# A change to a kernel

A Trainium2 kernel in Tile. Each change is traced through the code before it is run; then its result is given, and at the end why.

## The inputs

The reference program's inputs, by name, type and shape:

~~~text
x: float32 [3327, 256]
adj: float32 [3327, 3327]
L0_gnn_W: float32 [256, 256]
L0_gnn_b: float32 [256]
L0_ffn_Wg: float32 [8, 256]
L0_ffn_bg: float32 [8]
L0_ffn_W1: float32 [8, 1024, 256]
L0_ffn_b1: float32 [8, 1024]
L0_ffn_W2: float32 [8, 256, 1024]
L0_ffn_b2: float32 [8, 256]
L1_gnn_W_proj: float32 [256, 256]
L1_gnn_b_proj: float32 [256]
L1_gnn_W_gcn: float32 [256, 256]
L1_gnn_b_gcn: float32 [256]
L1_ffn_router_w: float32 [8, 256]
L1_ffn_w1: float32 [8, 256, 256]
L1_ffn_b1: float32 [8, 256]
L1_ffn_w2: float32 [8, 256, 256]
L1_ffn_b2: float32 [8, 256]
~~~

## The kernel

This version passes the check below. Parts that the changes do not touch are left out, as marked.

~~~python
from contextlib import ExitStack, nullcontext
from types import SimpleNamespace
import concourse.bass as bass
import concourse.tile as tile
from concourse import mybir
from concourse._compat import with_exitstack
from concourse.bass import ds, ts
from concourse.masks import make_identity
F32 = mybir.dt.float32
BF16 = mybir.dt.bfloat16
I32 = mybir.dt.int32
AF = mybir.ActivationFunctionType
ALU = mybir.AluOpType
AX = mybir.AxisListType
PSUM = bass.MemoryType.PSUM
SP = mybir.EngineType.SP
PE = mybir.EngineType.PE
DVE = mybir.EngineType.DVE
N = 3327
P = 128
NT = 26
NP = NT * P
D = 256
DC = D // P
E = 8
H = 1024
PW = 256
NPAN = NP // PW
NCHUNK = 2
CJ = NT // NCHUNK
RING = 6
PIECE = CJ * PW
TOPK = 700
GROUP = 32
TINY = 1e-30
EPS = 1e-5
K = 2
SB = 256
SG = SB // P
AWAY = 4 * SB
PAIRS_MAX = K * NP // SB
SINGLES = E
WT, ID = D, D + 1
RW = D + 2
SPARE = K * NP
EARLY_PANS = 8, 9
EARLY = 8
LATE_PAIRS = PAIRS_MAX - EARLY
LATE = LATE_PAIRS + SINGLES
YROWS = SPARE + (LATE + E) * SB
FIXED = (4, 6)
def late_order(fixed, spread):
    gap = LATE_PAIRS // fixed if spread else LATE_PAIRS + 1
    order = []
    for q in range(LATE_PAIRS):
        order.append(q)
        if (q + 1) % gap == 0 and (q + 1) // gap <= fixed:
            order.append(LATE_PAIRS + (q + 1) // gap - 1)
    return order + [q for q in range(LATE_PAIRS, LATE) if q not in order]
BEHIND, LAST_BEHIND = 5, 11
BEGUN, FIRST_TILES, MORE_TILES = 12, 14, 22
WARM = 54
TIERS = 3
PLAN_ROOM = {
# ... lines 65 to 67 left out
HALF = CJ * P
PARTS = [(0, 4), (4, 3), (7, 3), (10, 3)]
SIDE = 2
UNITS = (
# ... lines 72 to 74 left out
BLK = {"wide": 2048, "xT": 512, "narrow": 512, "xT_arms": 512}
# ... lines 76 to 89 left out
def places_of(loads, ends, free):
    at = {}
    for i, q in enumerate(loads):
        at[q] = free[i] if i < RING else at[ends[i - RING]]
    return at, [at[q] for q in ends[len(loads) - RING :]]
LOADS, ENDS = zip(*(piece_orders(u, side) for u, side in zip(UNITS, (SIDE, 0))))
AT0, BLOCKS0 = places_of(LOADS[0], ENDS[0], list(range(RING)))
AT1, BLOCKS1 = places_of(LOADS[1], ENDS[1], [BLOCKS0[i] for i in (4, 5, 0, 1, 2, 3)])
FOURS = [(t, min(4, NT - t)) for t in range(0, NT, 4)]
# ... lines 99 to 123 left out
):
    nc = tc.nc
    const = ctx.enter_context(tc.tile_pool(name="const", bufs=1))
    state = ctx.enter_context(tc.tile_pool(name="state", bufs=1))
    work = ctx.enter_context(tc.tile_pool(name="work", bufs=3))
    dram = ctx.enter_context(tc.tile_pool(name="dram", bufs=1, space=bass.MemoryType.DRAM))
    psh = ctx.enter_context(tc.tile_pool(name="psh", bufs=2, space=PSUM))
    psy = ctx.enter_context(tc.tile_pool(name="psy", bufs=4, space=PSUM))
    pst = ctx.enter_context(tc.tile_pool(name="pst", bufs=2, space=PSUM))
    x = state.tile([P, NT, D], F32, name="x")
    s = state.tile([P, NT, D], F32, name="s")
    ring = [state.tile([P, PIECE], F32, name=f"ring{i}") for i in range(RING)]
    pad = state.tile([P, 4 * HALF], F32, name="pad")
    cum = state.tile([P, NT + 1, E], BF16, name="cum")
    piece_at = dict(AT0)
    def piece(pan, k):
        return ring[piece_at[pan, k]].rearrange("p (c w) -> p c w", w=PW)
# ... lines 141 to 147 left out
    def blk(name, n):
        at = blk_places[name][blk_at[name] % len(blk_places[name])]
        blk_at[name] += 1
        return pad[:, at : at + n]
    proj_sb = const.tile([P, DC, D], F32, name="proj_sb")
    gates = []
    def turn_gate(w):
        g = dram.tile([E, D], F32, name=f"gate{len(gates)}")
        with nc.allow_non_contiguous_dma("a few thousand elements"):
            d = nc.sync.dma_start(out=g.rearrange("e d -> d e"), in_=w)
        gates.append(g)
        return d
    def load_tokens(t, n):
        nc.sync.dma_start(out=x[:, t : t + n, :], in_=x_in[:, t : t + n, :])
    def load_slice(pan, t, n):
        nc.sync.dma_start(out=piece(pan, 0)[:, t : t + n, :], in_=adjT[pan, 0, :, t : t + n, :])
# ... lines 164 to 172 left out
    ones_sq = const.tile([P, P], BF16, name="ones_sq")
    nc.gpsimd.memset(ones_sq, 1.0)
    warm = psy.tile([P, P], F32, name="ps_warm", tag="py")
    for _ in range(WARM):
        nc.tensor.matmul(warm, lhsT=ones_sq, rhs=ones_sq, start=True, stop=True)
    ident = const.tile([P, P], F32, name="ident")
    make_identity(nc, ident)
    ones = const.tile([P, 1], F32, name="ones")
    nc.gpsimd.memset(ones, 1.0)
    before = const.tile([P, P], BF16, name="before")
# ... lines 183 to 192 left out
    lower = const.tile([P, E, E], F32, name="lower")
    nc.gpsimd.memset(lower, 0.0)
    upto = const.tile([P, E, E], F32, name="upto")
# ... lines 196 to 200 left out
    which = const.tile([P, K, E], F32, name="which")
    for k in range(K):
        nc.gpsimd.memset(which[:, k, :], float(k))
    count_i = work.tile([P, LATE_PAIRS], I32, name="wide_i", bufs=1)
    nc.gpsimd.iota(count_i, pattern=[[1, LATE_PAIRS]], base=0, channel_multiplier=0)
    blocks = const.tile([P, LATE_PAIRS], F32, name="blocks")
    nc.gpsimd.tensor_copy(blocks, count_i)
    def counting(name, n, step):
        f = const.tile([P, n], F32, name=name)
        nc.gpsimd.tensor_scalar(f, blocks[:, 0:n], float(step), None, ALU.mult)
        return f
# ... lines 212 to 215 left out
    ids_i = work.tile([P, NT, K], I32, name="wide_i", bufs=1)
    nc.gpsimd.iota(ids_i, pattern=[[K * P, NT], [1, K]], base=0, channel_multiplier=K)
    ids = const.tile([P, NT, K], F32, name="ids")
    nc.gpsimd.tensor_copy(ids, ids_i)
    spare_i = work.tile([P, LATE, SG], I32, name="wide_i", bufs=1)
    nc.gpsimd.iota(spare_i, pattern=[[SB, LATE], [P, SG]], base=SPARE, channel_multiplier=1)
    spare = const.tile([P, LATE, SG], F32, name="spare")
    nc.gpsimd.tensor_copy(spare, spare_i)
    slot_i = work.tile([P, SG], I32, name="wide_i", bufs=1)
    nc.gpsimd.iota(slot_i, pattern=[[P, SG]], base=-AWAY, channel_multiplier=1)
    slot = const.tile([P, SG], F32, name="slot")
    nc.gpsimd.tensor_copy(slot, slot_i)
    early_table = const.tile([P, 2, EARLY], I32, name="early_table")
    done = const.tile([P, E], F32, name="done")
    rows_written, early_rows, outputs, last_product, last_y = [], [], [], [], []
    after = mybir.DependencyInfo(mybir.DependencyClass.Sync, mybir.DependencyReason.DATA)
    def follow(later, earlier):
        for o in earlier:
            tc.add_manual_dep(later.ins, o.ins.name, after, reason="same rows of DRAM")
    def behind(instructions):
        if instructions and any(i is instructions[-1].ins for i in nc.cur_bb.bb.instructions):
            return tc.issue_after(instructions[-1].ins)
        return nullcontext()
    def by_feature(name, w, t=None):
        if t is None:
            t = const.tile([P, DC, w.shape[1]], F32, name=name)
        nc.gpsimd.dma_start(out=t, in_=w.rearrange("(c p) n -> p c n", p=P))
        return t
    def on_all_partitions(name, b):
        t = const.tile([P, b.shape[1]], F32, name=name)
        nc.gpsimd.dma_start(out=t, in_=b.partition_broadcast(P))
        return t
    def plain(name, a):
        t = const.tile(list(a.shape), F32, name=name)
        nc.gpsimd.dma_start(out=t, in_=a)
        return t
    gnn_b_sb = const.tile([P, D], F32, name="gnn_b_sb")
    f0_bg_sb = on_all_partitions("f0_bg_sb", f0_bg[0:1, :])
    gate = state.tile([P, E, D], F32, name="gate")
    def load_gate(g):
        nc.gpsimd.dma_start(
            out=gate.rearrange("p e d -> p (e d)"),
            in_=g.rearrange("e d -> (e d)").unsqueeze(0).partition_broadcast(P),
        )
    last_normalized, last_shift = [], []
    def statistics(t0, n, kept=None):
        mv, guess = kept or (
            work.tile([P, n, 2], F32, name="ln_mv"), work.tile([P, n], I32, name="ln_guess")
        )
        for g in range(n):
            st = work.tile([P, 6], F32, name="ln_st")
            nc.vector.bn_stats(out=st, in_=x[:, t0 + g, :])
            nc.vector.bn_aggr(out=mv[:, g, :], in_=st)
        ve = work.tile([P, n], F32, name="ln_ve")
        nc.vector.tensor_scalar(ve, mv[:, :, 1], EPS, None, ALU.add)
        nw = work.tile([P, n], F32, name="ln_nw")
# ... lines 272 to 275 left out
        for _ in range(3):
# ... lines 277 to 280 left out
    def shifted(mv, rs, n):
        shift = work.tile([P, n], F32, name="ln_shift")
        last_shift[:] = [nc.vector.scalar_tensor_tensor(
            shift, mv[:, :, 0], -1.0, rs, ALU.mult, ALU.mult
        )]
        return shift
    def scaled(out, t, g, rs, shift):
        nc.scalar.activation(
            out, x[:, t, :], AF.Identity, bias=shift[:, g : g + 1], scale=rs[:, g : g + 1]
        )
    def layernorm(t0, n, stats=None, at=0, xn=None):
        mv, rs = stats or statistics(t0, n)
        if xn is None:
            xn = work.tile([P, n, K, RW], F32, name="xn")
        for g in range(n):
            last_normalized[:] = [nc.vector.tensor_scalar(
                xn[:, g, 0, 0:D], x[:, t0 + g, :], mv[:, at + g, 0:1], rs[:, at + g : at + g + 1],
                ALU.subtract, ALU.mult,
            )]
        return xn
    def by_features(xn, n, name="xnT"):
        return turned_tiles([xn[:, g, 0, :] for g in range(n)], name)
    def turned_tiles(tiles, name):
        n = len(tiles)
        xnT = work.tile([P, DC, n * P], F32, name=name, bufs=2)
        pt = pst.tile([P, DC, n * P], F32, name="pt", tag="pt")
        for g in range(n):
            for c in range(DC):
                nc.tensor.transpose(pt[:, c, ts(g, P)], tiles[g][:, ts(c, P)], ident)
        nc.scalar.copy(xnT, pt)
        return xnT
    def node_features(i, lhsT, w_sb):
        ps = psy.tile([P, D], F32, name="ps_s", tag="py")
        for c in range(DC):
            nc.tensor.matmul(
                ps, lhsT=lhsT[:, c, :], rhs=w_sb[:, c, :], start=(c == 0), stop=(c == DC - 1)
            )
        nc.scalar.copy(s[:, i, :], ps)
    def add_relu(x_tile, ps, b_sb):
        t = work.tile([P, D], F32, name="gnn_t", bufs=2)
        nc.vector.tensor_tensor(t, ps, b_sb, ALU.add)
        nc.vector.scalar_tensor_tensor(x_tile, t, 0.0, x_tile, ALU.max, ALU.add)
    def filtered(a):
        nc.vector.scalar_tensor_tensor(a, a, 0.0, a, ALU.max, ALU.mult)
        nc.scalar.activation(a, a, AF.Tanh)
    last_piece, output_loads = [], []
    waiting_pieces = []
    def expect(loads):
        waiting_pieces[:] = loads
    def load_pieces(n, prepare=None, earlier=()):
        for _ in range(min(n, len(waiting_pieces))):
            pan, k = waiting_pieces.pop(0)
            a = piece(pan, k)
            with behind(earlier):
                d = nc.sync.dma_start(out=a, in_=adjT[pan, k])
            last_piece[:] = [d]
            if prepare:
                prepare(pan, k, a)
    def aggregate(b_sb, prepare, after):
        load_pieces(RING - 2 * NCHUNK, prepare)
        for pan in range(NPAN):
            chunks = [piece(pan, k) for k in range(NCHUNK)]
            ps = [psy.tile([P, D], F32, name="ps_g", tag="py") for _ in range(PW // P)]
            for k in range(NCHUNK):
                for it in range(PW // P):
                    for c in range(CJ):
                        j = k * CJ + c
                        nc.tensor.matmul(
                            ps[it],
                            lhsT=chunks[k][:, c, ts(it, P)],
                            rhs=s[:, j, :],
                            start=(j == 0),
                            stop=(j == NT - 1),
                        )
            for it in range(PW // P):
# ... lines 356 to 358 left out
    def half(k, h):
        return s[:, k * CJ : (k + 1) * CJ, ts(h, P)]
    def sum_features():
        b11, b12, b21, b22 = (half(k, h) for k in range(2) for h in range(2))
        t3, t2, t4, t1 = half_sums
        nc.vector.tensor_tensor(t1, b11, b12, ALU.subtract)
        nc.vector.scalar_tensor_tensor(t2, t1, -1.0, b22, ALU.mult, ALU.subtract)
        nc.vector.scalar_tensor_tensor(t4, t2, -1.0, b21, ALU.mult, ALU.subtract)
        nc.vector.tensor_tensor(t3, b22, b12, ALU.subtract)
    def product(ps, b, a, first=True, hooks=()):
        hooks = dict(hooks)
        for c in range(CJ):
            nc.tensor.matmul(
                ps, lhsT=b[:, c, :], rhs=a[:, c, :], start=(first and c == 0),
                stop=(c == CJ - 1), skip_group_check=not first,
            )
            if c in hooks:
                hooks[c]()
    def add_pieces(out, other):
        for lo, n in PARTS:
            part = slice(lo, lo + n)
            nc.vector.tensor_tensor(out[:, part, :], out[:, part, :], other[:, part, :], ALU.add)
    def aggregate_first(b_sb, w, w_sb, begin, count, route, listed, freed):
        sums, waiting, copied, counts = {}, [], [], []
        units = UNITS[0]
        def start(pan):
            sums[pan] = [psy.tile([P, PW], F32, name="ps_g", tag="py") for _ in range(DC)]
        def add(pan, j):
            for c in range(DC):
                nc.tensor.matmul(
                    sums[pan][c],
                    lhsT=s[:, j, ts(c, P)],
                    rhs=piece(pan, j // CJ)[:, j % CJ, :],
                    start=(j == 0),
                    stop=(j == NT - 1),
                )
        def weigh(pan, g, it):
            ps = psh.tile([P, D], F32, name="ps_o", tag="ph")
            for c in range(DC):
                nc.tensor.matmul(
                    ps, lhsT=g[:, c, ts(it, P)], rhs=w_sb[:, c, :], start=(c == 0),
                    stop=(c == DC - 1),
                )
            add_relu(x[:, pan * (PW // P) + it, :], ps, b_sb)
        def finish():
            if not waiting:
                return
            todo = list(waiting)
            waiting.clear()
            if todo[0][0] < NPAN - 1:
                listed()
            for pan, g in todo:
                for it in range(PW // P):
                    weigh(pan, g, it)
            if todo[0][0] == NPAN - 1:
                listed()
            for _ in route([pan for pan, _ in todo]):
                pass
        def finishing():
            todo = [(pan, g, it) for pan, g in waiting for it in range(PW // P)]
            pans = [pan for pan, _ in waiting]
            waiting.clear()
            hooks = {}
            for i, q in enumerate(todo):
                hooks[1 + i * 12 // len(todo)] = lambda q=q: weigh(*q)
            return hooks, pans
        def sums_of():
            return work.tile([P, DC, PW], F32, name="xnT", bufs=2)
        def copy(out, ps):
            copied.append(nc.scalar.copy(out, ps))
        def count_next():
            if counts:
                count(*counts.pop(0), copied)
        def loads(n):
            for _ in range(n):
                counts.extend(waiting_pieces[:1])
                load_pieces(1)
        def free(pan, k):
            if waiting_pieces:
                loads(1)
            else:
                freed(pan, k)
        def rest(pan, first, hooks=(), behind_=BEHIND):
            hooks = dict(hooks)
            for j in range(first, NT):
                add(pan, j)
                if j == first + behind_:
                    finish()
                if j in hooks:
                    hooks[j]()
            g = sums_of()
            for c in range(DC):
                copy(g[:, c, :], sums[pan][c])
            waiting.append((pan, g))
        def pair(p1, p2, ps_x, ps_q, ps_b, ps_z):
            a11, a12, a21, a22 = (piece(pan, k) for pan in (p1, p2) for k in range(NCHUNK))
            b11, b21, b22 = half(0, 0), half(1, 0), half(1, 1)
            t3, t2, t4, t1 = half_sums
            hooks, pans = finishing()
            product(ps_x, b11, a11, hooks=hooks)
            g1, g2 = sums_of(), sums_of()
            copy(g1[:, 0, :], ps_x)
# ... lines 461 to 465 left out
            copy(g2[:, 0, :], ps_q)
            routing = route(pans)
            next(routing)
            add_pieces(a22, a11)
            count_next()
            product(ps_b, b21, a12)
            nc.vector.tensor_tensor(g1[:, 0, :], g1[:, 0, :], ps_b, ALU.add)
            add_pieces(a12, a22)
            next(routing)
            product(ps_z, t1, a21)
            copy(g2[:, 1, :], ps_z)
# ... lines 477 to 488 left out
            )
            for _ in routing:
                pass
            free(p1, 0)
            waiting.extend([(p1, g1), (p2, g2)])
# ... lines 494 to 497 left out
        with tc.issue_after(last_piece[0].ins):
            turn_gate(f0_wgT)
        loads(2)
        with tc.issue_after(last_piece[0].ins):
            turn_gate(f1_rT)
        for pan in range(SIDE):
            start(pan)
        for j in range(0, CJ, 2):
            for pan in range(SIDE):
                for i in range(j, min(j + 2, CJ)):
                    add(pan, i)
        for _ in range(SIDE):
            count_next()
        for pan in range(SIDE):
            free(pan, 0)
        for pan in range(SIDE):
# ... lines 514 to 516 left out
            count_next()
            rest(pan, CJ)
            free(pan, 1)
        for _ in range(NCHUNK * SIDE):
            count_next()
        banks = [psy.tile([P, PW], F32, name="ps_g", tag="py") for _ in range(4)]
        for u in units[SIDE:-1]:
            begin(u[0])
            pair(*u, *banks)
            banks.append(banks.pop(0))
        sums[NPAN - 1] = banks[0:2]
        for _ in range(NCHUNK):
            count_next()
        rest(NPAN - 1, 0, {CJ: layer0.turn_first}, LAST_BEHIND)
        return finish
    def rows_of(a, t0, n):
        return a[t0 * P : (t0 + n) * P, :].rearrange("(n p) d -> p n d", p=P)
    def scores(xns, n, all_n=None):
        sc = work.tile([P, all_n or n, E], F32, name="rt_sc", bufs=2)
        for g in range(n):
            xn = xns[g // 2][:, g % 2, 0, 0:D]
            for e in range(E):
                product = work.tile([P, D], F32, name="rt_product", bufs=1)
                nc.vector.scalar_tensor_tensor(
                    product, xn, 1.0, gate[:, e, :], ALU.mult, ALU.mult,
                    accum_out=sc[:, g, e : e + 1],
                )
        return sc
    def scores_by_product(xnT, n, w_sb, sc=None):
        pg = pst.tile([P, n, E], F32, name="pg", tag="pt")
        for g in range(n):
            for c in range(DC):
                nc.tensor.matmul(
                    pg[:, g, :],
                    lhsT=xnT[:, c, ts(g, P)],
                    rhs=w_sb[:, c, :],
                    start=(c == 0),
                    stop=(c == DC - 1),
                )
        if sc is None:
            sc = work.tile([P, n, E], F32, name="rt_sc", bufs=2)
        nc.vector.tensor_copy(sc, pg)
        return sc
    def top_two(sc, n):
        mine = sc.unsqueeze(3).to_broadcast([P, n, E, E])
        others = sc.unsqueeze(2).to_broadcast([P, n, E, E])
        gt = work.tile([P, n, E, E], F32, name="rt_gt", bufs=1)
        eq = work.tile([P, n, E, E], F32, name="rt_eq", bufs=1)
# ... lines 565 to 570 left out
        rank = work.tile([P, n, E], F32, name="rt_rank", bufs=2)
        nc.vector.tensor_reduce(rank, gt, AX.X, ALU.add)
        both = work.tile([P, n, E], BF16, name="rt_both", bufs=2)
        nc.vector.tensor_scalar(both, rank, float(K), None, ALU.is_lt)
        sel = work.tile([P, n, K, E], F32, name="rt_sel", bufs=2)
# ... lines 576 to 580 left out
        )
        return sel, chosen(sel, sc, n), both
    def chosen(sel, values, n):
        m = work.tile([P, n, K, E], F32, name="rt_m", bufs=2)
        nc.vector.tensor_tensor(
            m, sel, values.unsqueeze(2).to_broadcast([P, n, K, E]), ALU.mult
        )
        v = work.tile([P, n, K], F32, name="rt_v", bufs=2)
        nc.vector.tensor_reduce(v, m, AX.X, ALU.add)
        return v
    def weights(sc, n, bias=None, now=False):
        if bias is not None:
            nc.vector.tensor_tensor(sc, sc, bias.unsqueeze(1).to_broadcast([P, n, E]), ALU.add)
        sel, top, both = top_two(sc, n)
        d = work.tile([P, n], F32, name="rt_d", bufs=2)
        nc.vector.tensor_tensor(d, top[:, :, 1], top[:, :, 0], ALU.subtract)
        if now:
            nc.scalar.activation(d, d, AF.Exp)
            return sel, both, shares(d, n)
        return sel, both, d
    def shares(d, n):
        w = work.tile([P, n, K], F32, name="rt_w", bufs=2)
        nc.vector.tensor_scalar(w[:, :, 0], d, 1.0, None, ALU.add)
        nc.vector.reciprocal(w[:, :, 0], w[:, :, 0])
        nc.vector.tensor_tensor(w[:, :, 1], w[:, :, 0], d, ALU.mult)
        return w
    def normalized(t, n, on_scalar=False):
        stats = statistics(t, n)
        if not on_scalar:
            return [layernorm(t + at, 2, stats, at) for at in range(0, n, 2)]
        shift = shifted(*stats, n)
        xns = [work.tile([P, 2, K, RW], F32, name="xn") for _ in range(0, n, 2)]
        for g in range(n):
            scaled(xns[g // 2][:, g % 2, 0, 0:D], t + g, g, stats[1], shift)
        return xns
    routed = []
    def list_waiting():
        while routed:
            list_tokens(*routed.pop(0))
    def list_tokens(xns, sel, both, w, t0, n, xlist, group):
        if group == "0":
            nc.scalar.activation(w, w, AF.Exp)
        for i, xn in enumerate(xns):
            at = 2 * i
            nc.gpsimd.tensor_copy(xn[:, :, 1, 0:D], xn[:, :, 0, 0:D])
            nc.gpsimd.tensor_copy(xn[:, :, :, ID], ids[:, t0 + at : t0 + at + 2, :])
        pr = pst.tile([P, n, E], F32, name="pr", tag="pt")
# ... lines 628 to 632 left out
        if group == "0":
            w = shares(w, n)
        for i, xn in enumerate(xns):
            nc.gpsimd.tensor_copy(xn[:, :, :, WT], w[:, 2 * i : 2 * i + 2, :])
        row = work.tile([P, n, E], F32, name="rt_row", bufs=2)
# ... lines 638 to 640 left out
        idx = work.tile([P, n * K], I32, name="rt_idx", bufs=2)
        nc.vector.tensor_copy(idx, chosen(sel, row, n).rearrange("p n k -> p (n k)"))
        for g in range(n):
            for k in range(K):
                q = g * K + k
                row_ = xns[g // 2][:, g % 2, k, :]
                d = scatter(xlist, idx[:, q : q + 1], row_, "rows" + group)
                tc.declare_no_dep(d.ins, group="early" + group, reason="not rows of full blocks")
                rows_written.append(d)
    def scatter(a, index, rows_, group):
        d = nc.gpsimd.indirect_dma_start(
            out=a[:, :],
            out_offset=bass.IndirectOffsetOnAxis(ap=index, axis=0),
            in_=rows_,
            in_offset=None,
        )
        tc.declare_no_dep(d.ins, group=group, reason="all have rows of their own")
        tc.add_to_no_dep_group(group, d.ins)
        return d
    def tokens(routed, name="pl_cnt"):
        pc = pst.tile([P, E], F32, name="pc", tag="pt")
        nc.tensor.matmul(pc, lhsT=ones_sq, rhs=cum[:, routed, :], start=True, stop=True)
        cnt = work.tile([P, E], F32, name=name, bufs=1)
        nc.vector.tensor_copy(cnt, pc)
        return cnt
    room = []
    def temporary(name, *dims):
        if not room:
            t = work.tile([P, *dims], F32, name=name, bufs=1)
            return t
        free, places = room
        n = 1
        for d in dims:
            n *= d
        at = places.setdefault(name, sum(PLAN_ROOM[q] for q in places))
        assert n <= PLAN_ROOM[name]
        t = free[:, at : at + n]
        return t.rearrange("p (a b) -> p a b", b=dims[1]) if len(dims) == 2 else t
    def parts_of(cnt, less, name):
        nr = rows.shape[1]
        lim = work.tile([P, E], F32, name="pl_lim", bufs=1)
        nc.vector.tensor_scalar(lim, cnt, float(-less), None, ALU.add)
        more = work.tile([P, E, nr], F32, name="pl_more", bufs=1)
# ... lines 684 to 689 left out
        nb = work.tile([P, E], F32, name=name, bufs=1)
        nc.vector.tensor_reduce(nb, more, AX.X, ALU.add)
        return nb
    def by_tier(a):
        return a.rearrange("p (r e) -> p r e", e=E)
    def steps(nb, n):
        nv = nb.shape[1]
        tiers = nv // E
        ee = work.tile([P, tiers, E, E], F32, name="pl_ee", bufs=1)
# ... lines 699 to 705 left out
        end = work.tile([P, nv], F32, name="pl_end", bufs=1)
# ... lines 707 to 719 left out
    def in_tiers(nb, base, tiers):
        nbt = work.tile([P, tiers * E], F32, name="pl_nbt", bufs=1)
        baset = work.tile([P, tiers * E], F32, name="pl_baset", bufs=1)
# ... lines 723 to 738 left out
    def ids_and_leads(v, nb, base, size):
        nv = nb.shape[1]
        nc.vector.memset(v, 1.0)
        for r in range(E, nv, E):
            nc.vector.memset(v[:, 0, r - 1 : r], float(1 - E))
        lead = v[:, 1, 0 : nv - 1]
        nc.vector.scalar_tensor_tensor(
            lead, nb[:, 0 : nv - 1], float(size), base[:, 0 : nv - 1], ALU.mult, ALU.add
        )
        nc.vector.tensor_tensor(lead, lead, base[:, 1:nv], ALU.subtract)
    def taken(out, nb, end, room):
        nc.vector.tensor_tensor(out, nb, end, ALU.subtract)
        nc.vector.tensor_scalar(out, out, float(room), 0.0, ALU.add, ALU.max)
        nc.vector.tensor_tensor(out, out, nb, ALU.min)
    def sums_before(past, v, n, m):
        nv = v.shape[2]
        sums = work.tile([P, m, n], F32, name="pl_sums", bufs=1)
        for q in range(m):
            tmp = temporary("pl_tmp", n, nv)
            nc.vector.tensor_tensor(
                tmp, past, v[:, q, :].unsqueeze(1).to_broadcast([P, n, nv]), ALU.mult
            )
            nc.vector.tensor_reduce(sums[:, q, :], tmp, AX.X, ALU.add)
        return sums
    def plan_early(pans):
# ... lines 764 to 767 left out
        v = work.tile([P, 3, 2 * E], F32, name="pl_v", bufs=1)
        ids_and_leads(v, nb2, base2, SB)
        sums = sums_before(past, v, EARLY, 2)
        row = work.tile([P, EARLY], F32, name="pl_row", bufs=1)
# ... lines 772 to 776 left out
        took2 = work.tile([P, 2 * E], F32, name="pl_took2", bufs=1)
        taken(took2, nb2, end, EARLY)
        nc.vector.tensor_tensor(done, took2[:, 0:E], took2[:, E:], ALU.add)
    def plan(place=None):
# ... lines 781 to 795 left out
        took3 = work.tile([P, TIERS * E], F32, name="pl_took3", bufs=1)
        taken(took3, nbt, end, LATE_PAIRS)
        took = work.tile([P, E], F32, name="pl_took", bufs=1)
# ... lines 799 to 801 left out
        base = work.tile([P, E], F32, name="pl_base", bufs=1)
# ... lines 803 to 807 left out
        singles_f = work.tile([P, 1], F32, name="pl_singles_f", bufs=1)
# ... lines 809 to 811 left out
    def usual(covered, small, tier=None):
        most = work.tile([P, 1], F32, name="pl_most", bufs=1)
        ok = work.tile([P, 1], F32, name="pl_ok", bufs=1)
        for i, (tiles, rows_) in enumerate(covered):
# ... lines 816 to 829 left out
        flag = work.tile([P, 1], I32, name="pl_flag", bufs=1)
        nc.vector.tensor_copy(flag, ok)
        return nc.values_load(flag[0:1, 0:1], min_val=0, max_val=1)
    def places(cnt, nb, base, size, starts_, n, at, table, own, aside):
        nv = nb.shape[1]
        end, past = steps(nb, n)
        last = work.tile([P, nv], F32, name="pl_last", bufs=1)
# ... lines 837 to 844 left out
        v = work.tile([P, 3, nv], F32, name="pl_v", bufs=1)
# ... lines 846 to 850 left out
        row = work.tile([P, n], F32, name="pl_row", bufs=1)
# ... lines 852 to 854 left out
        first = work.tile([P, n], F32, name="pl_first", bufs=1)
# ... lines 856 to 862 left out
        used = work.tile([P, n], F32, name="pl_used", bufs=1)
# ... lines 864 to 878 left out
    def experts(xlist, ys, group, fixed, n_hidden, func, w1T, b1, w2T, b2, copy, order_of_places, kept=None,
# ... lines 880 to 897 left out
        def expert(t, late, engines):
            table, col = late[0] if t >= EARLY else early_table, col_of(t)
            if known and t >= EARLY:
                if col < known[0]:
                    return col % E
                if known[1] and engines != [SP]:
                    return known[1][col - known[0]]
            return nc.values_load(table[0:1, 0, col : col + 1], engines=engines, min_val=0, max_val=E - 1)
        def know(n):
            known[:] = [n, None]
        def know_rest(late):
            _, known[1] = nc.values_load_multi_w_load_instructions(
                late[0][0:1, 0, known[0] : LATE_PAIRS + fixed], engines=[PE, DVE], min_val=0,
                max_val=E - 1,
            )
        def col_of(t):
            return t if t < EARLY else order[t - EARLY]
        def groups_of(t):
            return SG if t < EARLY or order[t - EARLY] < LATE_PAIRS else 1
        def load(late):
            with behind([b[0] for b in loaded[-1:]]):
                load_one(late)
# ... lines 920 to 924 left out
            def view(name):
                q, at, n = where[name]
                return ring[order_of_places[(base + q) % RING]][:, at : at + n]
# ... lines 928 to 962 left out
        def turned(xb, n, place=None):
            pt = psh.tile([P, DC, n * P], F32, name="ptb", tag="ph")
            for g in range(n):
                for c in range(DC):
                    nc.tensor.transpose(pt[:, c, ts(g, P)], xb[:, g, ts(c, P)], ident)
            xT = blk("xT", DC * SB) if place is None else place
            xT = xT.rearrange("p (c b) -> p c b", c=DC)
            xT = xT[:, :, 0 : n * P]
            copy(xT, pt)
            return xT
        def halves(a, k, i):
            return a[:, k * hc_n // 2 : (k + 1) * hc_n // 2, ts(i, P)]
        def prepare(t):
# ... lines 976 to 988 left out
            tokens_ = [
                work.tile([P, DC, 2 * P], F32, name=name, bufs=2).rearrange(
# ... lines 991 to 995 left out
        def weighed_bias(t):
            xb, bb2 = loaded[t][1], loaded[t][5]
            y = blk("narrow", SG * D).rearrange("p (g d) -> p g d", d=D)
            with behind(last_hidden):
                for g in range(SG):
                    nc.scalar.activation(y[:, g, :], bb2, AF.Copy, scale=xb[:, g, WT : WT + 1])
            return y
        def difference(sums, hT):
            a11, a21 = halves(hT, 0, 0), halves(hT, 0, 1)
            nc.vector.tensor_tensor(sums[1][2], a11, a21, ALU.subtract)
        def first(xT, w1, bb1, n, sums=None):
            hT = blk("narrow" if kept else "wide", hc_n * SB)
            hT = hT.rearrange("p (c b) -> p c b", b=SB)[:, :, 0 : n * P]
            for hc in range(hc_n):
                ps = psh.tile([P, n * P], F32, name="ps_h", tag="ph")
# ... lines 1011 to 1024 left out
        def place_of(t, late):
            xb, col, n = loaded[t][1], col_of(t), groups_of(t)
            index = work.tile([P, SG], I32, name="index", bufs=6)[:, 0:n]
            with behind(last_y):
                if t < EARLY:
                    nc.vector.tensor_copy(index, xb[:, :, ID])
                else:
                    _, own, aside = late[0:3]
                    index_f = index.bitcast(F32)
                    nc.vector.tensor_tensor(index_f, xb[:, :, ID], own[:, col, 0:n], ALU.mult)
                    nc.vector.tensor_tensor(index, index_f, aside[:, col, 0:n], ALU.add)
            return index
        def put(y, index, g):
            d = scatter(ys, index[:, g : g + 1], y[:, g, :], "outputs" + group)
            tc.declare_no_dep(d.ins, group="read" + group, reason="not rows read by then")
            outputs.append(d)
        def second_seven(t, late, hT, sums, y):
# ... lines 1042 to 1049 left out
            ps_x, ps_q, ps_b, ps_z = (
                psy.tile([P, P], F32, name="ps_y", tag="py") for _ in range(4)
            )
            def multiply(ps, a, b, first=True):
                for c in range(hc_n // 2):
                    last_product[:] = [nc.tensor.matmul(
                        ps, lhsT=a[:, c, :], rhs=b[:, c, :], start=(first and c == 0),
                        stop=(c == hc_n // 2 - 1), skip_group_check=not first,
                    )]
            def put_in(g, half_, ps):
                part = y[:, g, ts(half_, P)]
                last_y[:] = [nc.vector.scalar_tensor_tensor(
                    part, ps, xb[:, g, WT : WT + 1], part, ALU.mult, ALU.add
                )]
# ... lines 1064 to 1080 left out
        def second(t, late, hT):
# ... lines 1082 to 1090 left out
            else:
                if not several:
                    wide = blk("wide", H // P * SB)
                    for at in range(0, H // P * SB, SG * D):
                        y = wide[:, at : at + SG * D]
                        several.append(y.rearrange("p (g d) -> p g d", d=D))
                y = several.pop(0)
            for g in range(n):
                ps = psy.tile([P, D], F32, name="ps_y", tag="py")
# ... lines 1100 to 1112 left out
        ready = {}
        def turn_first():
            ready[0] = turned(loaded[0][1], groups_of(0))
        always = EARLY + LATE_PAIRS + fixed
        ahead = {}
        def prepare_next():
            t = len(started)
            ahead[t] = prepare(t)
        def step(late, end=always, place=None, between=None):
            t = len(started)
            started.append(t)
            while len(loaded) < min(t + RING // places, end):
                load(late)
            if t not in ready:
# ... lines 1127 to 1132 left out
            if between:
                with behind(last_hidden):
                    between()
            if t + 1 < min(len(loaded), end):
                ready[t + 1] = turned(loaded[t + 1][1], groups_of(t + 1), place)
            if sums:
# ... lines 1139 to 1141 left out
        def steps_to(late, stop):
            while len(started) < stop:
                step(late, max(stop, always))
        def rest(late):
            steps_to(late, always)
            n_singles = nc.values_load(late[3][0:1, 0:1], min_val=0, max_val=SINGLES)
            with tc.If(n_singles > fixed):
                steps_to(late, total)
        def tiers_done():
            return EARLY + order.index(E - 1) + 1
        def state():
            several.clear()
            return list(started), list(loaded), dict(ready), list(outputs)
        def back_to(old):
            several.clear()
            started[:], loaded[:], outputs[:] = old[0], old[1], old[3]
            known.clear()
            ready.clear()
            ready.update(old[2])
        return SimpleNamespace(
            load=load, step=step, rest=rest, loaded=loaded, steps_to=steps_to, started=started,
            state=state, back_to=back_to, know=know, know_rest=know_rest,
            turn_first=turn_first, prepare_next=prepare_next, tiers_done=tiers_done(), always=always,
        )
    def load_outputs(yt, ys, t0, n, written, group=None):
        d = nc.sync.dma_start(
            out=yt,
            in_=ys[t0 * P * K : (t0 + n) * P * K, :].rearrange(
                "(n p k) d -> p n (k d)", p=P, k=K
            ),
        )
        follow(d, written)
        if group:
            tc.add_to_no_dep_group(group, d.ins)
        output_loads.append(d)
    def add_loaded(yt, t0, n):
        x_t = x[:, t0 : t0 + n, :]
        for k in range(K):
            nc.vector.tensor_tensor(x_t, x_t, yt[:, :, k * D : (k + 1) * D], ALU.add)
    def add_outputs(yt, ys, t0, n):
        load_outputs(yt, ys, t0, n, outputs)
        add_loaded(yt, t0, n)
    xlist0 = dram.tile([E * NP, RW], F32, name="xlist0")
    xlist1 = dram.tile([E * NP, RW], F32, name="xlist1")
    ys0 = dram.tile([YROWS, D], F32, name="ys0")
    ys1 = dram.tile([YROWS, D], F32, name="ys1")
    positive = const.tile([P, NPAN, PW // GROUP, NCHUNK], F32, name="positive")
    below = const.tile([P, 1], F32, name="below")
    nc.gpsimd.memset(below, -TINY)
    nc.gpsimd.memset(cum[:, 0, :], 0.0)
    def fill(*lists):
        with tc.issue_after(last_piece[0].ins):
            room_ = work.tile([P, DC, 2 * P], F32, name="h2T", bufs=2).rearrange("p c n -> p (c n)")
# ... lines 1195 to 1217 left out
            layernorm(t0, n0, xn=s[:, t0 : t0 + n0, :].unsqueeze(2))
            continue
        with behind(last_shift):
            mv, rs = statistics(t0, n0)
            shift = shifted(mv, rs, n0)
        for g in range(n0):
            scaled(s[:, t0 + g, :], t0 + g, g, rs, shift)
    g1_wg_sb = const.tile([P, DC, D], F32, name="g1_wg_sb")
    f1_r_sb = const.tile([P, DC, E], F32, name="f1_r_sb")
    f1_b1_sb = const.tile(list(f1_b1.shape), F32, name="f1_b1_sb")
    g1_bp_sb = const.tile(list(g1_bp.shape), F32, name="g1_bp_sb")
    for t, w in [
        (gnn_b_sb, g0_b[0:1, :].partition_broadcast(P)),
        (g1_wg_sb, g1_wg.rearrange("(c p) n -> p c n", p=P)),
        (f1_r_sb, f1_rT.rearrange("(c p) n -> p c n", p=P)),
        (f1_b1_sb, f1_b1),
        (g1_bp_sb, g1_bp),
    ]:
        follow(nc.gpsimd.dma_start(out=t, in_=w), last_normalized)
    def count(pan, k, copied):
        for i in range(PW // GROUP):
            sign = work.tile([P, CJ, GROUP], BF16, name="sign", bufs=1)
            with behind(copied):
                nc.scalar.activation(
                    sign, piece(pan, k)[:, :, ts(i, GROUP)], AF.Sign, bias=below,
                    accum_out=positive[:, pan, i, k : k + 1],
                )
    layer0 = experts(
        xlist0, ys0, "0", FIXED[0], H, AF.Relu, f0_w1T, f0_b1, f0_w2T, f0_b2,
        nc.scalar.copy, BLOCKS0, seven=range(3, EARLY + LATE_PAIRS + FIXED[0] - 1),
    )
    def tiles_of(pans):
        return pans[0] * (PW // P), len(pans) * (PW // P)
    def route0(pans):
        if pans[0] == 0:
            load_gate(gates[0])
        t, n = tiles_of(pans)
        xns = normalized(t, n, on_scalar=n == 4)
        yield
        sc = scores(xns, n)
        yield
        routed.append((xns, *weights(sc, n, f0_bg_sb), t, n, xlist0, "0"))
    def listed0():
        if not routed or len(routed) == 1 and routed[0][4] == 0:
            return
        last = routed[-1][4] + routed[-1][5]
        list_waiting()
        if last == EARLY_PANS[0] * (PW // P):
            plan_early(EARLY_PANS[0])
    freed = []
    def freed0(pan, k):
        freed.append((pan, k))
        if len(freed) % NCHUNK == 0:
            layer0.load(None)
    def begin(pan):
        if pan in (1, 8):
            fill(xlist0 if pan == 1 else xlist1)
    finish_last = aggregate_first(gnn_b_sb, g0_w, proj_sb, begin, count, route0, listed0, freed0)
    layer0.step(None, between=finish_last)
    layer0.step(None)
    with tc.issue_after(last_product[0].ins):
        list_waiting()
    by_feature(None, g1_wp, proj_sb)
    nc.gpsimd.dma_start(out=gnn_b_sb, in_=g1_bg[0:1, :].partition_broadcast(P))
    ng = NPAN * PW // GROUP
    pc = pst.tile([1, ng * NCHUNK], F32, name="pcr", tag="pt")
    nc.tensor.matmul(
        pc, lhsT=ones, rhs=positive.rearrange("p n i k -> p (n i k)"), start=True, stop=True
    )
    sums = const.tile([1, ng], F32, name="most_sums")
    nc.vector.tensor_reduce(sums, pc.rearrange("o (n k) -> o n k", k=NCHUNK), AX.X, ALU.add)
    most_all = const.tile([1, 1], F32, name="most_all")
# ... lines 1290 to 1293 left out
    most_int = const.tile([1, 1], I32, name="most_int")
    nc.vector.tensor_copy(most_int, most_all)
    late = plan(positive.rearrange("p n i k -> p (n i k)"))
    layer0.steps_to(late, layer0.tiers_done)
    written = list(outputs)
    layer0.steps_to(late, layer0.always - 5)
    in_s = s.rearrange("p n d -> p (n d)")
    at = BEGUN * K * D
    layer0.step(late, place=in_s[:, at : at + DC * SB])
    first_usual = usual(
        [(BEGUN, late[4][:, E : 2 * E])],
        [(late[5][0:1, :], FIXED[0]), (most_all, TOPK + 0.5)],
    )
    before_branch, rows_before = layer0.state(), list(rows_written)
    begun_stats = (
        const.tile([P, BEGUN, 2], F32, name="begun_mv"), const.tile([P, BEGUN], I32, name="begun_rs")
    )
    begun = []
    for t, n in FOURS:
        if t < BEGUN:
            yt = in_s[:, t * K * D : (t + n) * K * D]
            begun.append((yt.rearrange("p (n d) -> p n d", n=n), t, n))
    def add_begun():
        for b in begun:
            add_loaded(*b)
# ... lines 1319 to 1322 left out
    def turned_pairs():
        for i, (t0, n0) in enumerate(FOURS):
            yt = ring[outputs_at[i % NCHUNK]][:, 0 : n0 * K * D]
            yt = yt.rearrange("p (n d) -> p n d", n=n0)
            with behind(normal):
# ... lines 1328 to 1332 left out
                for at in range(0, n0, 2):
                    xn = layernorm(t0 + at, 2, stats, t0 + at if t0 < BEGUN else at)
                    xnT = by_features(xn, 2)
                    if at + 2 == n0:
                        normal.append(last_normalized[0])
                    yield t0 + at, xnT
    def second_features(t, xnT):
        n = 2
        h2T = work.tile([P, DC, n * P], F32, name="h2T", bufs=2)
        for oc in range(DC):
            ps = psh.tile([P, n * P], F32, name="ps_p", tag="ph")
            for c in range(DC):
                nc.tensor.matmul(
                    ps,
                    lhsT=proj_sb[:, c, ts(oc, P)],
                    rhs=xnT[:, c, :],
                    start=(c == 0),
                    stop=(c == DC - 1),
                )
            h2 = nc.scalar.activation(h2T[:, oc, :], ps, AF.Tanh, bias=g1_bp_sb[:, oc : oc + 1])
        second.append(h2)
        for g in range(n):
            node_features(t + g, h2T[:, :, ts(g, P)], g1_wg_sb)
    def between():
        load_gate(gates[1])
# ... lines 1358 to 1360 left out
        for pair in turned_pairs():
            waiting.append(pair)
            if len(waiting) > 1:
                second_features(*waiting.pop(0))
        second_features(*waiting.pop(0))
# ... lines 1366 to 1370 left out
        for pan in range(ahead):
            n_loads = len(begun) + (NCHUNK if pan == 0 else 0)
            load_pieces(NCHUNK, filter_behind, output_loads[0:n_loads])
    def filter_chunk(pan, k, a):
        with behind(normal if pan == ahead else ()):
            nc.vector.tensor_scalar(a, a, 0.0, None, ALU.max)
        nc.scalar.activation(a, a, AF.Square)
        nc.scalar.activation(a, a, AF.Tanh)
    def filter_behind(pan, k, a):
        first = pan == 0 and k == 0
        with tc.issue_after(normal[-2 if first else -1].ins):
            nc.vector.tensor_scalar(a, a, 0.0, None, ALU.max)
        with tc.issue_after(second[-3 if first else -2].ins):
            for q in range(4):
                part = a.rearrange("p c w -> p (c w)")[:, ts(q, PIECE // 4)]
                nc.scalar.activation(part, part, AF.Square)
                nc.scalar.activation(part, part, AF.Tanh)
    w2_all = in_s[:, 0 : E * DC * D].rearrange("p (e c d) -> p e c d", e=E, c=DC)
    def new_layer1():
        return experts(
            xlist1, ys1, "1", FIXED[1], D, AF.Gelu, f1_w1, f1_b1, f1_w2, f1_b2,
            nc.scalar.copy, BLOCKS1, kept=(EARLY // 2, w2_all, gate, f1_b1_sb),
        )
    def after1(layer1, pan):
        t, n = tiles_of([pan])
        list_waiting()
        xns = normalized(t, n)
        sc = scores(xns, n) if pan < NPAN - 1 else scores_by_product(by_features(xns[0], n), n, f1_r_sb)
        routed.append((xns, *weights(sc, n, now=True), t, n, xlist1, "1"))
        x_t = x[:, t : t + n, :]
        nc.gpsimd.tensor_tensor(x_t, x_t, xns[0][:, :, 0, 0:D], ALU.add)
        if pan == EARLY_PANS[1]:
            plan_early(EARLY_PANS[1])
        if NPAN - 3 <= pan < NPAN - 1:
            for _ in range(NCHUNK):
                layer1.load(None)
    def panels1(layer1, turn=False):
        def after(pan):
            if pan < NPAN - 1:
                after1(layer1, pan)
                if turn and pan == NPAN - 2:
                    layer1.turn_first()
            else:
                list_waiting()
        return after
# ... lines 1416 to 1429 left out
    def finish(groups):
        for i, (t, n) in enumerate(groups):
            yt = ring[i % RING][:, 0 : n * K * D].rearrange("p (n d) -> p n d", n=n)
            add_outputs(yt, ys1, t, n)
            nc.scalar.dma_start(out=rows_of(out, t, n), in_=x[:, t : t + n, :])
    with tc.If(first_usual > 0) as arms:
# ... lines 1436 to 1460 left out
        with tc.If(second_usual > 0) as inner:
            layer1.know(2 * E)
            waiting, asked, added, k = [], [], [], 0
            def store_added(until):
                while added and added[0][1] <= until:
                    t, n = added.pop(0)[0]
                    nc.scalar.dma_start(out=rows_of(out, t, n), in_=x[:, t : t + n, :])
            while len(layer1.started) < layer1.always:
# ... lines 1469 to 1478 left out
                if waiting and at > waiting[0][1] + (1 if k < FIRST_TILES // 2 else 2):
                    tiles, _, written = waiting.pop(0)
                    yt = ring[k % RING][:, PIECE - 2 * K * D :].rearrange("p (n d) -> p n d", n=2)
                    load_outputs(yt, ys1, *tiles, written, "read1")
                    asked.append((yt, tiles, at))
                    k += 1
                if at in (EARLY + E, EARLY + 2 * E):
                    tiles = range(0, FIRST_TILES, 2) if at == EARLY + E else range(FIRST_TILES, MORE_TILES, 2)
                    waiting.extend(((t, 2), at, list(outputs)) for t in tiles)
            assert not waiting
            store_added(at)
# ... lines 1490 to 1503 left out
    with arms.Else():
# ... lines 1505 to 1515 left out
        with tc.If(most_reg > TOPK) as many:
            with tc.tile_pool(name="topk", bufs=1) as tk:
# ... lines 1518 to 1529 left out
def topk_rows(tc, pool, places, psy, pst, adj, s, x, b_sb, ident, filtered, add_relu):
# ... lines 1531 to 1535 left out
    with tc.For_i(0, NT, 1) as i:
        nc.sync.dma_start(out=f, in_=adj[ts(i, P), :])
        filtered(f)
        thr = pool.tile([P, 1], I32, name="thr")
        nc.vector.memset(thr, 0)
        cand = pool.tile([P, 1], I32, name="cand")
        cnt = pool.tile([P, 1], F32, name="cnt_k")
        enough = pool.tile([P, 1], I32, name="enough")
# ... lines 1544 to 1553 left out
        room = pool.tile([P, 1], F32, name="room")
# ... lines 1555 to 1557 left out
        lim = pool.tile([P, 1], F32, name="lim")
        nc.vector.memset(lim, 0.0)
        cand_l = pool.tile([P, 1], F32, name="cand_l")
        fits = pool.tile([P, 1], F32, name="fits")
# ... lines 1562 to 1574 left out
        for j in range(0, NT, 2):
            pt = pst.tile([P, 2, P], F32, name="ptk", tag="pt")
# ... lines 1577 to 1579 left out
        ps = psy.tile([P, D], F32, name="ps_k", tag="py")
# ... lines 1581 to 1605 left out
):
# ... lines 1607 to 1609 left out
    def columns(b, n):
        b = np.asarray(b)
        return np.moveaxis(b.reshape(*b.shape[:-1], n, P), -1, 0)
# ... lines 1613 to 1640 left out
    for name, a in arrays.items():
        a = np.ascontiguousarray(a)
        feeds[f"in_{name}"] = a
        args.append(
            nc.dram_tensor(
# ... lines 1646 to 1648 left out
    args.append(nc.dram_tensor("out_x", (NP, D), F32, kind="ExternalOutput").ap())
# ... lines 1650 to 1654 left out
~~~

## The check

Each version is built for the chip and then run in the instruction-level simulator with its race detector on. The run must end, and the outputs must be finite and agree with the reference within bounds. A version can fail by a data race, a semaphore race, a deadlock, NaN or inf, wrong values, a read of memory that it has not written, or a refusal by the build. The simulator fills memory that was never written with NaN and refuses most reads of bytes that still belong to an earlier tile. Tile gives a tile its slot at its first write; tiles of one tag take their slots in the order in which the code first writes them, while other ready work may be reordered; a deadlock over slots is found when the kernel is built. The race detector takes semaphore waits and drains, with what follows from them, as order. Queue order serves between TensorE's matmuls and transposes, except in the row-tile case below; on another engine it does not order a compute instruction's write after an earlier compute instruction's read, whatever the distance. It also counts as data races, when nothing orders them, two engines on one PSUM bank and 32-partition quadrant, reads included; two matmuls from different row tiles of one tiling mode into one bank and quadrant; and two Pool instructions in which different Q7 cores both read or both write the same 16 partitions, the cores being counted from each operand's start partition. A wait on an engine's compute instruction covers its earlier compute instructions. Most reads of SBUF or PSUM bytes last written under another tensor's name are refused, padding included.

## Change 1, to the kernel above

~~~diff
--- before.py
+++ after.py
@@ -412,8 +412,16 @@
                     weigh(pan, g, it)
             if todo[0][0] == NPAN - 1:
                 listed()
-            for _ in route([pan for pan, _ in todo]):
-                pass
+            routing = route([pan for pan, _ in todo])
+            if len(todo) == 1:
+                for _ in routing:
+                    pass
+            else:
+                next(routing)
+                last_pair.append(routing)
+        last_pair = []
+        def route_last_pair():
+            next(last_pair[0], None)
         def finishing():
             todo = [(pan, g, it) for pan, g in waiting for it in range(PW // P)]
             pans = [pan for pan, _ in waiting]
@@ -527,13 +535,14 @@
         sums[NPAN - 1] = banks[0:2]
         for _ in range(NCHUNK):
             count_next()
-        rest(NPAN - 1, 0, {CJ: layer0.turn_first}, LAST_BEHIND)
+        hooks = {CJ: layer0.turn_first, CJ + 7: route_last_pair, NT - 1: route_last_pair}
+        rest(NPAN - 1, 0, hooks, LAST_BEHIND)
         return finish
     def rows_of(a, t0, n):
         return a[t0 * P : (t0 + n) * P, :].rearrange("(n p) d -> p n d", p=P)
-    def scores(xns, n, all_n=None):
-        sc = work.tile([P, all_n or n, E], F32, name="rt_sc", bufs=2)
-        for g in range(n):
+    def scores(xns, n, tiles=None):
+        sc = work.tile([P, n, E], F32, name="rt_sc", bufs=2)
+        for g in tiles or range(n):
             xn = xns[g // 2][:, g % 2, 0, 0:D]
             for e in range(E):
                 product = work.tile([P, D], F32, name="rt_product", bufs=1)
@@ -1224,12 +1233,14 @@
             scaled(s[:, t0 + g, :], t0 + g, g, rs, shift)
     g1_wg_sb = const.tile([P, DC, D], F32, name="g1_wg_sb")
     f1_r_sb = const.tile([P, DC, E], F32, name="f1_r_sb")
+    f0_wg_sb = const.tile([P, DC, E], F32, name="f0_wg_sb")
     f1_b1_sb = const.tile(list(f1_b1.shape), F32, name="f1_b1_sb")
     g1_bp_sb = const.tile(list(g1_bp.shape), F32, name="g1_bp_sb")
     for t, w in [
         (gnn_b_sb, g0_b[0:1, :].partition_broadcast(P)),
         (g1_wg_sb, g1_wg.rearrange("(c p) n -> p c n", p=P)),
         (f1_r_sb, f1_rT.rearrange("(c p) n -> p c n", p=P)),
+        (f0_wg_sb, f0_wgT.rearrange("(c p) n -> p c n", p=P)),
         (f1_b1_sb, f1_b1),
         (g1_bp_sb, g1_bp),
     ]:
@@ -1254,7 +1265,13 @@
         t, n = tiles_of(pans)
         xns = normalized(t, n, on_scalar=n == 4)
         yield
-        sc = scores(xns, n)
+        if pans[-1] == NPAN - 2:
+            xnT = by_features(xns[0], 2, "h2T")
+            yield
+            sc = scores([None] + xns[1:], n, range(2, n))
+            scores_by_product(xnT, 2, f0_wg_sb, sc[:, 0:2, :])
+        else:
+            sc = scores(xns, n)
         yield
         routed.append((xns, *weights(sc, n, f0_bg_sb), t, n, xlist0, "0"))
     def listed0():
~~~

### Trace

1. The diff, hunk by hunk.
   - `finish()`: the loop that drained `route(...)` becomes one `next(routing)` when `todo` has two panels. The generator is kept in `last_pair`, and `route_last_pair` advances it one yield per call.
   - Last `rest`: hooks at j = CJ = 13, CJ + 7 = 20 and NT - 1 = 25.
   - `scores`: the parameter `all_n` goes and `tiles` comes; `rt_sc` keeps [P, n, E].
   - Constants: new `f0_wg_sb` [P, 2, 8] F32, 64 bytes per partition, loaded by a GpSimd DMA from `f0_wgT`.
   - `route0`: when `pans[-1] == NPAN - 2` there is an extra `by_features(xns[0], 2, "h2T")` (tags `h2T` and `pt`), an extra `yield`, scores for tiles 2 and 3 on VectorE, and scores for tiles 0 and 1 by TensorE (tag `pt`) into `sc[:, 0:2, :]`.

2. Which calls reach the new `else` in `finish`? NPAN = 3328 / 256 = 13, SIDE = 2, and `units[SIDE:-1]` are unpacked as pairs. Panels 0 and 1 are singles. For pan 0, `rest(pan, CJ)` calls `finish` at j = 18 with `waiting` empty. For pan 1 it finds one entry, so the generator is drained in full. Panel 1 is then taken by `finishing()` in the first `pair`, and each later pair takes the pair before it. The body of UNITS is left out, but `tiles_of` needs consecutive panels and 12 is the last single, so the last pair is taken as (10, 11). It is still in `waiting` when `rest(12, 0, ...)` starts. At j = 0 + LAST_BEHIND = 11 `finish` sees two entries, and the new branch runs.

3. Is the new weight operand sound? `turn_gate(w)` writes `g.rearrange("e d -> d e")` from `w`, so `f0_wgT` is [256, 8]. `rearrange("(c p) n -> p c n", p=P)` gives [128, 2, 8], which is the tile's shape. `follow` orders the DMA behind `last_normalized`. Tile tracks the tile `f0_wg_sb` from that DMA to the matmuls, so its bytes are written under its own name before the read.

4. Are the product's operands legal? `xnT` is [P, 2, 256] F32 in SBUF and `lhsT=xnT[:, c, ts(g, P)]` is 128 x 128. `pg` is [P, 2, 8] F32, 64 bytes, within one PSUM bank. The PSUM page of the Trainium skill says the first matmul of a group clears the written bits over the whole 2 KiB bank. Here group g = 0 is complete (c = 0, 1) before g = 1 starts, so nothing still accumulating is cleared. The copy out by `nc.vector.tensor_copy(sc, pg)` has one PSUM input and an SBUF output, which is allowed.

5. `scores([None] + xns[1:], n, range(2, n))`: g = 2 and 3 index `xns[1]`; index 0, the `None`, is not touched. Columns 2 and 3 of `sc` come from VectorE, and 0 and 1 from the copy. All four tiles of `sc` are filled.

6. Slots: `xn` has bufs=3. At j = 11 `listed()` runs before `route`, so the entry of panels 8 and 9 is listed, and its two `xn` tiles can free up ahead of the new two. `h2T` has bufs=2 and the same shape [P, 2, 256] as in `fill`, which ran at panels 1 and 8. `pt` and `pg` share a tag of 2 banks, each evacuated by ScalarE or VectorE. No cycle is visible here.

7. Does the kept generator reach its end? Yields of `route0` for pans (10, 11): Y1 after `normalized`; Y2 after `by_features`; Y3 after the `if`/`else`. Only after Y3 comes `routed.append((xns, *weights(sc, n, f0_bg_sb), t, n, xlist0, "0"))`.
   - j = 11, `next(routing)` in `finish`: stops at Y1.
   - j = 20, `route_last_pair`: stops at Y2, with `xnT` made.
   - j = 25, `route_last_pair`: runs `scores` and `scores_by_product`, stops at Y3.

   Three advances and three yields. A fourth advance is needed for the append.

8. Is there a fourth advance elsewhere? `last_pair` is local to `aggregate_first`, and `route_last_pair` is named only in the hooks dict. The function returns `finish`, which is called later as `between=finish_last`. There `todo` is [(12, g)], length 1, so a new generator for panel 12 is made and drained; `last_pair[0]` is not touched. Lines 494 to 497 and the others left out in this function stand before the `rest` call or inside `pair`, and the diff adds nothing there. So `weights` and the append for tiles 20 to 23 never happen. Had the branch only the original two yields, the third advance would have ended it.

9. What then lists tiles 20 to 23? In `finish_last`, `todo[0][0] == NPAN - 1` calls `listed()`, that is `listed0`: `if not routed ...: return`, with `routed` empty since j = 11. Then `route([12])` appends t = 24, n = 2, and `list_waiting()` after the second `layer0.step` lists it. The calls of `list_tokens` for layer 0 therefore cover tiles 0 to 19 and then 24 and 25. Tiles 20 to 23 are skipped.

10. Which bytes lack a writer? `cum` is [P, NT + 1, E]. Its row 0 is zeroed, and `tokens(routed)` multiplies ones by `cum[:, routed, :]` to get counts of all tokens before that tile, so row t carries the running sum. The lines of `list_tokens` that extend it are left out; the printed use points to tile t giving row t + 1. Rows 21 to 24 then have no writer before tile 24 builds on row 24. The simulator holds NaN there. NaN would go into `pr`, `row` and the cast to `idx`, and into the counts that `plan` uses.

11. Independently of `cum`, the tokens of tiles 20 to 23 are never scattered to `xlist0`, so no expert puts out rows 20 * 256 to 24 * 256 - 1 of `ys0` for them. `ys0` is a DRAM tile whose rows are written by `put` through the token ids. `load_outputs` later reads `ys[t0 * P * K : (t0 + n) * P * K, :]` for all FOURS, the one at t = 20 included. Those 1024 rows hold NaN. Even if the unseen `cum` lines were harmless, NaN reaches the activations of 512 tokens.

12. Does the build object to the dropped work? `sc`, `xnT` and `xns` have writers and simply lose their later reader. Nothing printed requires a reader. The 64 bytes of constants are a small growth, and the full SBUF total cannot be formed from the printed lines.

13. Weighing. The certain fault is the generator left at its third yield: the routing of panels 10 and 11 is never appended on any schedule. Its effect is met in the simulator when unwritten `cum` (or later `ys0`) bytes, filled with NaN, enter arithmetic. That is a read without a writer by cause, but by the stated fill it shows as NaN on the way, so E is forecast ahead of G; finite wrong values are less likely, since the missing rows cannot be finite. No race or deadlock was found that is certain before it.

Verdict before the run: it produces NaN or inf (chance of passing: 3 in 100).

### Result

The version read memory that it had not written, or went out of bounds.

~~~text
RuntimeError: Attempt to read data for sbuf tensor cum_84 (id: 15) accessed memory that's uninitialized
~~~

## Trying a fix

Step 7 found this fault: three advances leave `route0` for panels 10 and 11 at its third yield. The uninitialized `cum_84` of the message is the tile `cum`, whose missing rows step 10 derives. The generator must be drained before `finish_last` calls `listed`.

~~~diff
--- before.py
+++ after.py
@@ -423,4 +423,7 @@
         def route_last_pair():
             next(last_pair[0], None)
+        def end_last_pair():
+            for _ in last_pair[0]:
+                pass
         def finishing():
             todo = [(pan, g, it) for pan, g in waiting for it in range(PW // P)]
@@ -536,5 +539,5 @@
         for _ in range(NCHUNK):
             count_next()
-        hooks = {CJ: layer0.turn_first, CJ + 7: route_last_pair, NT - 1: route_last_pair}
+        hooks = {CJ: layer0.turn_first, CJ + 7: route_last_pair, NT - 1: end_last_pair}
         rest(NPAN - 1, 0, hooks, LAST_BEHIND)
         return finish
~~~

At j = 25 the loop passes Y3 and appends tiles 20 to 23. The later `listed()` then lists them before panel 12 is normalized, so `cum` and the scattered rows are complete and `xn` stays within three slots. No tile is added. The remaining risk is a fault hidden so far: the extra `h2T` and `pt` tiles, or a TensorE score that changes a close choice of expert. Chance of passing: 87 in 100.

The patched version passed the check.

The run confirms that draining at j = 25 cures the fault; the version was not run on a chip. No part of the change is given up: turning stays at j = 20. "must be drained before `finish_last` calls `listed`" is too strict: by the printed lines it need only precede panel 12's append, since `list_waiting()` would list both in order. The rows of step 10, which the try calls the missing ones, rest on left-out lines; the lost append does not.

## Why change 1 failed

The deciding rule is Python's generator counting, from the code: a generator with three yields needs a fourth advance to run what follows the last one. The check's refusal of unwritten reads, shown by the message, made the loss visible. Before the change, `finish` drained `route(...)` with a `for` loop, which reaches the append whatever the number of yields. A chip would be harmed (not run): 512 tokens would never be routed in layer 0, and leftover bytes would serve as counts.

The trace in hindsight. The cause was reached, but the outcome was missed: a refused read was forecast as NaN. Steps 7 and 8 decided it.

Step 10, "NaN would go into `pr`, `row` and the cast to `idx`", is false: the simulator stopped at the read of `cum`. Step 13, "by the stated fill it shows as NaN on the way", is false for the same reason; the check lists reading unwritten memory as its own failure. Step 11, "NaN reaches the activations of 512 tokens", was never reached. Step 12 is wrong to list `xnT` among the tiles that "simply lose their later reader": its reader, `scores_by_product`, runs in the third advance, as step 7 says.

Step 10's row mapping rested on left-out lines; the result confirms an unwritten part of `cum`, not which rows. The unwritten rows of `ys0` in step 11 are a second effect of the same missing append, and the patched version lacks it.

To carry over. When a generator is advanced by hand instead of drained by a loop, or gains a yield, count the advances needed to pass its last yield, and follow what the code after it alone writes.
